# A change to a kernel

A Trainium2 kernel in Tile. Each change is traced through the code before it is run; then its result is given, and at the end why.

## The inputs

From the reference program:

~~~python
kernel_name = 'mk_gnn_preln_d1_gnn_r8_08bc4e'
_drawn_inputs = setup_inputs
def setup_inputs(seed: int=0):
    np.random.seed(seed)
    _w = jnp.asarray
    def _rec_inputs():
        import jax
        import jax.numpy as jnp
        _gk = jax.random.key(seed)
        x = -0.0003713 + 1 * jax.random.normal(jax.random.fold_in(_gk, 1), (12500, 128), jnp.float32)
        _s = jax.random.randint(jax.random.fold_in(_gk, 2), (200000,), 0, 12500, jnp.int32)
        _d = jax.random.randint(jax.random.fold_in(_gk, 3), (200000,), 0, 12500, jnp.int32)
        _loop = jnp.arange(12500, dtype=jnp.int32)
        src = jnp.concatenate([_s, _d, _loop])
        dst = jnp.concatenate([_d, _s, _loop])
        _o = jnp.argsort(dst, stable=True)
        src = src[_o]
        dst = dst[_o]
        edge_attr_48 = -4.21973e-05 + 0.999841 * jax.random.normal(jax.random.fold_in(_gk, 12), (412500, 48), jnp.float32)
        return (x, src, dst, edge_attr_48)
    x, src, dst, edge_attr_48 = _rec_inputs()
    def _L0_gnn_setup():
        import jax, jax.numpy as jnp
        import numpy as np
        N_NODES = 12500
        N_EDGES = 200000
        NODE_DIM = 128
        EDGE_DIM = 48
        GLOBAL_DIM = 64
        N_GRAPHS = 64
        HIDDEN = 256
        key = jax.random.key(seed)
        ks = jax.random.split(key, 9)
        nodes = jax.random.normal(ks[0], (N_NODES, NODE_DIM), dtype=jnp.float32)
        edges = jax.random.normal(ks[1], (N_EDGES, EDGE_DIM), dtype=jnp.float32)
        edge_index = jax.random.randint(ks[2], (2, N_EDGES), 0, N_NODES, dtype=jnp.int64)
        batch = jnp.sort(jax.random.randint(ks[3], (N_NODES,), 0, N_GRAPHS, dtype=jnp.int64))
        graph_globals = jax.random.normal(ks[4], (N_GRAPHS, GLOBAL_DIM), dtype=jnp.float32)
        in_dim = NODE_DIM + EDGE_DIM + GLOBAL_DIM
        s1 = 1.0 / np.sqrt(in_dim)
        s2 = 1.0 / np.sqrt(HIDDEN)
        W1 = jax.random.uniform(ks[5], (in_dim, HIDDEN), minval=-s1, maxval=s1, dtype=jnp.float32)
        b1 = jax.random.uniform(ks[6], (HIDDEN,), minval=-s1, maxval=s1, dtype=jnp.float32)
        W2 = jax.random.uniform(ks[7], (HIDDEN, NODE_DIM), minval=-s2, maxval=s2, dtype=jnp.float32)
        b2 = jax.random.uniform(ks[8], (NODE_DIM,), minval=-s2, maxval=s2, dtype=jnp.float32)
        return {'nodes': nodes, 'edges': edges, 'edge_index': edge_index, 'batch': batch, 'graph_globals': graph_globals, 'W1': W1, 'b1': b1, 'W2': W2, 'b2': b2}
    _L0_gnn_all = _L0_gnn_setup()
    _L0_gnn_in = {k: v for k, v in _L0_gnn_all.items() if k in ('graph_globals', 'W1', 'b1', 'W2', 'b2')}
    del _L0_gnn_all
    return {'x': x, 'src': src, 'dst': dst, 'edge_attr_48': edge_attr_48, 'L0_gnn_graph_globals': _L0_gnn_in['graph_globals'], 'L0_gnn_W1': _L0_gnn_in['W1'], 'L0_gnn_b1': _L0_gnn_in['b1'], 'L0_gnn_W2': _L0_gnn_in['W2'], 'L0_gnn_b2': _L0_gnn_in['b2']}
def setup_inputs(seed=0):
    import zlib
    import numpy as np
    out = dict(_drawn_inputs(seed))
    spreads = {}
    factors = {'L0_gnn_b1': 4.149}
    for name, (base, spread) in spreads.items():
        noise = np.random.default_rng([zlib.crc32(name.encode()), seed]).standard_normal(out[name].shape)
        drawn = base * np.exp(spread * noise) if base else spread * noise
        out[name] = jnp.asarray(drawn.astype(out[name].dtype))
    for name, factor in factors.items():
        out[name] = (out[name] * factor).astype(out[name].dtype)
    return out
~~~

## The kernel

This version passes the check below. Lines that stand in the diff are not repeated here, as marked.

~~~python
from contextlib import ExitStack
import concourse.bass as bass
import concourse.tile as tile
from concourse import mybir
from concourse.bass import ds
from concourse._compat import with_exitstack
F32 = mybir.dt.float32
I32 = mybir.dt.int32
AF = mybir.ActivationFunctionType
OP = mybir.AluOpType
AX = mybir.AxisListType
DVE = mybir.EngineType.DVE
PSUM = bass.MemoryType.PSUM
P = 128
EPS = 1e-5
@with_exitstack
def kernel_body(
    ctx: ExitStack,
    tc: tile.TileContext,
    x: bass.AP,
    dst: bass.AP,
    edge_attr: bass.AP,
    graph_globals: bass.AP,
    W1: bass.AP,
    b1: bass.AP,
    W2: bass.AP,
    b2: bass.AP,
    out: bass.AP,
):
    nc = tc.nc
    N, D = x.shape
    E, DE = edge_attr.shape
    G = graph_globals.shape[1]
    H = W1.shape[1]
    NH = H // P
    HI = 64
# ... lines 37 to 65 stand in the diff
        assert N % (4 * P) % 2 == 0 and N % (4 * P) <= 2 * P
        blocks.append((0, N % (4 * P) // 2, 2))
        n0 = N % (4 * P)
    while n0 < N:
        r = 4 if N - n0 > 4 * P else 2
# ... lines 71 to 94 stand in the diff
    w2 = const.tile([P, NH, D], F32)
    b1_sb = const.tile([P, NH], F32)
# ... lines 97 to 107 stand in the diff
        k = m - m % 16
# ... lines 109 to 211 stand in the diff
            xv = xt.rearrange("p r d -> p (r d)")[:, :r * D]
            for p0, p1 in by_rows(m):
                nc.sync.dma_start(xv[p0:p1], rows_of(x, a + p0 * r, p1 - p0, r))
            xs[j] = xt
# ... lines 216 to 222 stand in the diff
                nc.vector.bn_aggr(mv[:m, q, :], st[:m, q, :])
            scale[j] = st, mv
# ... lines 225 to 237 stand in the diff
        def plus_b2(j):
            a, m, r = blocks[j]
            xb = mp.tile([P, 4, D], F32, name="xb", bufs=4)
            nc.gpsimd.tensor_tensor(xb[:m, :r], xs[j][:m, :r], b2_sb[:m, None, :].to_broadcast([m, r, D]), OP.add)
            xbs[j] = xb
        def normal(j):
            a, m, r = blocks[j]
            xn = mp.tile([P, 4, D], F32, name="xn")
            for q in range(r):
                nc.scalar.activation(xn[:m, q], xs[j][:m, q], AF.Relu,
                                     bias=shift[j][:m, q:q + 1], scale=scale[j][:m, q:q + 1])
            ht[j] = xn
        def turn(j):
            a, m, r = blocks[j]
            pt = ps_t.tile([P, 512], F32, name="pt")
            for q in range(r):
                nc.tensor.transpose(pt[:, q * m:(q + 1) * m], ht[j][:m, q], ident[:m, :m])
            ht[j] = pt
        def keep(j):
            a, m, r = blocks[j]
            hT = mp.tile([P, 4 * P], F32, name="hT")
            nc.scalar.copy(hT[:, :m * r].rearrange("d (p r) -> d r p", r=r),
                           ht[j][:, :m * r].rearrange("d (r p) -> d r p", r=r))
            ht[j] = hT
        def bank(j, h):
            n = blocks[j][1] * blocks[j][2]
            small = n <= 256
            if h == 0 or not small:
                banks[j] = ps_h.tile([P, 512], F32, name="ph")
            return n, small, banks[j][:, 256 * h * small:256 * h * small + n]
        def first_h(j):
            for h in range(NH):
                n, small, ph = bank(j, h)
# ... lines 271 to 295 stand in the diff
            for h in range(NH):
                nc.scalar.activation(hids[j][:, h, :r, :m], hids.pop((j, h)).rearrange("h (p r) -> h r p", r=r),
# ... lines 298 to 317 stand in the diff
            nc.gpsimd.dma_start(w1a[HI:K2], W1[D:D + DE])
            nc.gpsimd.dma_start(w1u, W1[D + DE:D + DE + G])
            with nc.allow_non_contiguous_dma(reason="a few hundred numbers, once"):
                nc.gpsimd.dma_start(b1_sb, b1.rearrange("(a p) -> p a", p=P))
                nc.gpsimd.dma_start(u, graph_globals[0:1].rearrange("a g -> g a"))
# ... lines 323 to 473 stand in the diff
                           skip_runtime_bounds_check_because="clamped to 0..1 on the chip")
    with tc.If(isbad >= 1):
        WA = HI
        BA = 100
        assert N % BA == 0
        with tc.tile_pool(name="any", bufs=1) as ap, tc.tile_pool(
            name="ps_any", bufs=1, space=PSUM
        ) as pp:
            lo_row = ap.tile([1, NCH + 1], I32, name="lo_row")
            hi_row = ap.tile([1, NCH + 1], I32, name="hi_row")
            nc.gpsimd.memset(aggT, 0.0)
            def limits(df, rows, c0):
                sp = ap.tile([P, 2], F32, name="sp")
                nc.vector.tensor_reduce(sp[:rows, 0:1], df, AX.X, OP.min)
                nc.vector.tensor_reduce(sp[:rows, 1:2], df, AX.X, OP.max)
                nc.vector.tensor_scalar(sp[:rows], sp[:rows], 0.0, float(N - 1), OP.max, OP.min)
                for s, row in ((0, lo_row), (1, hi_row)):
                    pr = pp.tile([1, P], F32, name="pr")
                    nc.tensor.transpose(pr[:, :rows], sp[:rows, s:s + 1], ident[:rows, :rows])
                    nc.vector.tensor_copy(row[:, c0:c0 + rows], pr[:, :rows])
                return sp
            for c0 in range(0, NCH, P):
                rows = min(P, NCH - c0)
                di = ap.tile([P, CE], I32, name="di2")
                nc.sync.dma_start(di[:rows], dst[c0 * CE:(c0 + rows) * CE].rearrange("(c e) -> c e", e=CE))
                df = ap.tile([P, CE], F32, name="df2")
                nc.vector.tensor_copy(df[:rows], di[:rows])
                sp = limits(df[:rows], rows, c0)
                nc.vector.tensor_scalar(df[:rows], df[:rows], sp[:rows, 0:1], None, OP.subtract)
                dv = df.rearrange("c (p t) -> c t p", t=T)
                for t in range(T):
                    pt = pp.tile([P, P], F32, name="pt2")
                    nc.tensor.transpose(pt[:, :rows], dv[:rows, t, :], ident[:rows, :rows])
                    nc.scalar.copy(rel[:, c0:c0 + rows, t], pt[:, :rows])
            ta = NCH * CE
            d1 = ap.tile([1, TAIL], I32, name="d1")
            nc.sync.dma_start(d1, dst[None, ta:E])
            f1 = ap.tile([1, TAIL], F32, name="f1")
            nc.vector.tensor_copy(f1, d1)
            sp = limits(f1, 1, NCH)
            nc.vector.tensor_scalar(f1, f1, sp[0:1, 0:1], None, OP.subtract)
            for t in range(T):
                pt = pp.tile([P, P], F32, name="pt2")
                nc.tensor.transpose(pt[:TP, :1], f1.rearrange("c (p t) -> c t p", t=T)[:, t, :], ident[:1, :1])
                nc.scalar.copy(relt[:TP, t:t + 1], pt[:TP, :1])
            def windows(e, r_view, c, k):
                lo, hi = [nc.values_load(row[0:1, c], min_val=0, max_val=N - 1,
                                         skip_runtime_bounds_check_because="clamped to 0..N-1 on the chip")
                          for row in (lo_row, hi_row)]
                r = ap.tile([P, T], F32, name="r")
                nc.vector.tensor_scalar(r[:k], r_view, float(WA), None, OP.add)
                with tc.For_i(lo, hi + 1, WA) as at:
# ... lines 526 to 532 stand in the diff
                        nc.tensor.matmul(ps, e[:k, t * DE:(t + 1) * DE], oh[:k, t, :],
                                         start=(t == 0), stop=(t == T - 1))
                    to = aggT[:DE, ds(at + BEFORE, WA)]
                    nc.vector.tensor_tensor(to, to, ps, OP.add)
            with tc.For_i(0, NCH, 1) as c:
# ... lines 538 to 546 stand in the diff
                st = ap.tile([P, 6], F32, name="st2")
                mv = ap.tile([P, 2], F32, name="mv2")
                sc = ap.tile([P, 1], F32, name="sc2")
                sh = ap.tile([P, 1], F32, name="sh2")
                nc.vector.bn_stats(st[:BA], xt[:BA])
                nc.vector.bn_aggr(mv[:BA], st[:BA])
                nc.scalar.activation(sc[:BA], mv[:BA, 1:2], AF.Sqrt, bias=eps[:BA])
                nc.vector.reciprocal(sc[:BA], sc[:BA])
                nc.vector.scalar_tensor_tensor(sh[:BA], mv[:BA, 0:1], -1.0, sc[:BA], OP.mult, OP.mult)
                xn = ap.tile([P, D], F32, name="xn2")
                nc.scalar.activation(xn[:BA], xt[:BA], AF.Relu, bias=sh[:BA], scale=sc[:BA])
                pt = pp.tile([P, P], F32, name="pt2")
                nc.tensor.transpose(pt[:, :BA], xn[:BA], ident[:BA, :BA])
# ... lines 560 to 566 stand in the diff
                    nc.tensor.matmul(ph, w1h[:, h * P:(h + 1) * P], hT, start=True, stop=False)
                    nc.tensor.matmul(ph, w1a[:DE, h * P:(h + 1) * P], ag[:DE], start=False, stop=True)
                    nc.scalar.activation(hid[:, h], ph, AF.Relu, bias=bias[:, h:h + 1])
                po = pp.tile([P, D], F32, name="po2")
                for h in range(NH):
                    nc.tensor.matmul(po[:BA], hid[:, h], w2[:, h], start=(h == 0), stop=(h == NH - 1))
                ot = ap.tile([P, D], F32, name="ot2")
                nc.vector.tensor_tensor(ot[:BA], po[:BA], xt[:BA], OP.add)
                nc.vector.tensor_tensor(ot[:BA], ot[:BA], b2_sb[:BA], OP.add)
                nc.sync.dma_start(out[ds(a, BA)], ot[:BA])
_INS = ["x", "dst", "edge_attr_48", "L0_gnn_graph_globals", "L0_gnn_W1", "L0_gnn_b1", "L0_gnn_W2", "L0_gnn_b2"]
_OUTS = [((12500, 128), "float32")]
def kernel(**inputs):
    import numpy as _np
    import concourse.bacc as _bacc
    import concourse.tile as _tile
    from concourse import mybir as _mybir
    from concourse.bass_utils import run_bass_kernel_spmd as _run
    nc = _bacc.Bacc("TRN2", target_bir_lowering=False, num_devices=1)
    arrays, args = {}, []
    for name in _INS:
        a = _np.ascontiguousarray(inputs[name])
        arrays[f"in_{name}_dram"] = a
        args.append(nc.dram_tensor(f"in_{name}_dram", a.shape, _mybir.dt.from_np(a.dtype), kind="ExternalInput").ap())
    for i, (shape, dtype) in enumerate(_OUTS):
        dt = _mybir.dt.from_np(_np.dtype(dtype))
        args.append(nc.dram_tensor(f"out_{i}_dram", shape, dt, kind="ExternalOutput").ap())
    with _tile.TileContext(nc) as tc:
        kernel_body(tc, *args)
    r = _run(nc, [arrays], core_ids=[0])
    got = tuple(r.results[0][f"out_{i}_dram"] for i in range(len(_OUTS)))
    return got[0]
~~~

## The check

Each version is built for the chip and then run in the instruction-level simulator with its race detector on. The run must end, and the outputs must be finite and agree with the reference within bounds. A version can fail by a data race, a semaphore race, a deadlock, NaN or inf, wrong values, a read of memory that it has not written, or a refusal by the build. The simulator fills memory that was never written with NaN and refuses most reads of bytes that still belong to an earlier tile. Tile gives a tile its slot at its first write; tiles of one tag take their slots in the order in which the code first writes them, while other ready work may be reordered; a deadlock over slots is found when the kernel is built.

## Change 1, to the kernel above

~~~diff
--- before.py
+++ after.py
@@ -37,29 +37,31 @@
     K2 = HI + DE
     T = 6
     CE = P * T
-    CG = 3
-    GE = CG * CE
     W = 32
-    BEFORE, STEP = 40, 24
-    WG = STEP * (CG - 1) + W
+    CH = P // W
+    CS = 2 * CH
+    ES = CS * CE
+    BEFORE, SECOND, WP = 118, 102, 116
+    WG = SECOND + WP
     NCH = E // CE
-    NGF = NCH // CG
+    NSF = NCH // CS
     TAIL = E - NCH * CE
-    assert NCH % CG == 0 and TAIL % T == 0 and 0 < TAIL
+    NS = NSF + 1
+    assert NCH == NSF * CS + 1 and TAIL % T == 0 and 0 < TAIL
     TP = TAIL // T
-    NG = NGF + 1
     PER = 11
-    SPAN = GE * N * PER // E
+    SPAN = ES * N * PER // E
     EACH = -(-SPAN // PER)
-    NGP = -(-NG // PER) * PER
-    HALF = GE * N // (2 * E)
+    NSP = -(-NS // PER) * PER
+    HALF = (2 * CH + 1) * CE * N // (2 * E)
+    LAST = (2 * NCH - 1) * CE * N // (2 * E)
     SLACK = 47
-    def centre(g):
-        return SPAN * (g // PER) + EACH * (g % PER) + HALF
-    def low(g):
-        return max(0, min(N - 1, centre(g) - SLACK))
-    def high(g):
-        return max(0, min(N - 1, centre(g) + SLACK))
+    def centre(s):
+        return SPAN * (s // PER) + EACH * (s % PER) + HALF if s < NSF else LAST
+    def low(s):
+        return max(0, min(N - 1, centre(s) - SLACK))
+    def high(s):
+        return max(0, min(N - 1, centre(s) + SLACK))
     blocks = []
     n0 = 0
     if N % (4 * P):
@@ -71,24 +73,23 @@
         blocks.append((n0, P, r))
         n0 += r * P
     NBL = len(blocks)
-    NS = NG // 2
-    assert NG % 2 == 0
-    ready = [max(g for g in range(NG) if low(g) - BEFORE < a + m * r) // 2 for a, m, r in blocks]
-    parts = [(0, 30)]
+    ready = [max(s for s in range(NS) if low(s) - BEFORE < a + m * r) for a, m, r in blocks]
+    parts = [(0, 4 * CS)]
     while parts[-1][0] + parts[-1][1] < NCH:
         c0 = parts[-1][0] + parts[-1][1]
-        parts.append((c0, min(126, NCH - c0)))
+        parts.append((c0, min(P, NCH - c0)))
     const = ctx.enter_context(tc.tile_pool(name="const", bufs=1))
     rel = const.tile([P, NCH, T], F32)
     relt = const.tile([P, T], F32)
-    aggT = const.tile([DE, N + BEFORE + HI], F32)
-    at_i = const.tile([1, NGP], I32)
+    aggT = const.tile([HI + DE, N + WG], F32)
+    at_i = const.tile([1, NSP], I32)
     bad = const.tile([1, 1], I32)
     ident = const.tile([P, P], F32)
-    iota = const.tile([P, HI], F32)
-    ones = const.tile([P, 1], F32)
+    iota = const.tile([P, P], F32)
+    ones = const.tile([P, P], F32)
     eps = const.tile([P, 1], F32)
     over = const.tile([P, 1], F32)
+    overp = const.tile([P, 1], F32)
     w1h = const.tile([D, H], F32)
     w1a = const.tile([P, H], F32)
     w1u = const.tile([G, H], F32)
@@ -97,11 +98,11 @@
     u = const.tile([G, 1], F32)
     b2_sb = const.tile([P, D], F32)
     bias = const.tile([P, NH], F32)
-    def load_edges(e, c0, n):
+    def load_edges(e, c, n):
         nc.sync.dma_start(
-            e[:, :n], edge_attr[c0 * CE:(c0 + n) * CE].rearrange("(c p t) d -> p c (t d)", p=P, t=T))
+            e[:, :n], edge_attr[c * CE:(c + n) * CE].rearrange("(c p t) d -> p c (t d)", p=P, t=T))
     def load_tail(e):
-        nc.sync.dma_start(e[:TP, 0], edge_attr[NCH * CE:E].rearrange("(p t) d -> p (t d)", t=T))
+        nc.sync.dma_start(e[:TP], edge_attr[NCH * CE:E].rearrange("(p t) d -> p (t d)", t=T))
     def rows_of(ap, a, m, r):
         return ap[a:a + m * r].rearrange("(p r) d -> p (r d)", r=r)
     def by_rows(m):
@@ -109,103 +110,167 @@
         return [(0, k)] + ([(k, m)] if k < m else [])
     fast = ExitStack()
     with fast:
-        ep = fast.enter_context(tc.tile_pool(name="edges", bufs=14))
-        ohp = fast.enter_context(tc.tile_pool(name="oh", bufs=4))
+        ep = fast.enter_context(tc.tile_pool(name="edges", bufs=22))
+        ohp = fast.enter_context(tc.tile_pool(name="oh", bufs=3))
         dp = fast.enter_context(tc.tile_pool(name="dst", bufs=2))
         xp = fast.enter_context(tc.tile_pool(name="x", bufs=4))
         mp = fast.enter_context(tc.tile_pool(name="mlp", bufs=2))
-        ps_agg = fast.enter_context(tc.tile_pool(name="ps_agg", bufs=1, space=PSUM))
+        ps_agg = fast.enter_context(tc.tile_pool(name="ps_agg", bufs=2, space=PSUM))
+        ps_p = fast.enter_context(tc.tile_pool(name="ps_p", bufs=2, space=PSUM))
         ps_t = fast.enter_context(tc.tile_pool(name="ps_t", bufs=1, space=PSUM))
         ps_h = fast.enter_context(tc.tile_pool(name="ps_h", bufs=2, space=PSUM))
         ps_o = fast.enter_context(tc.tile_pool(name="ps_o", bufs=1, space=PSUM))
         one = fast.enter_context(tc.tile_pool(name="once", bufs=1))
-        NACC = 4
-        acc = [ps_agg.tile([P, 512], F32, name=f"ps{i}") for i in range(NACC)]
-        NCK = 2 * len(parts) + 2
+        NCK = 4 * len(parts) + 2
         chk = one.tile([P, NCK + 1], F32)
-        offrow = one.tile([1, 126], F32)
-        off = one.tile([126, 1], F32)
-        mids = one.tile([1, NGP], I32)
-        cen = one.tile([1, NGP], F32)
-        dev = one.tile([1, NGP], F32)
-        devc = one.tile([1, NGP], F32)
-        edges, onehots, xs, scale, shift, xbs, ht, hids, pos, outs = ({} for _ in range(10))
-        banks, dsts, reps = {}, {}, {}
+        cen = one.tile([1, NSP], F32)
+        dev = one.tile([1, NSP], F32)
+        devc = one.tile([1, NSP], F32)
+        pos = one.tile([P, NS, 2], F32)
+        wcol = one.tile([P, 2], F32)
+        wi = one.tile([P, 1], I32)
+        perm = one.tile([P, CH, P // CH], F32)
+        quarter = one.tile([P, CH], F32)
+        same_c = one.tile([P, CH, W], F32)
+        same_h = one.tile([P, P // CH], F32)
+        NSB = 3
+        sums = [one.tile([P, 2, P], F32, name=f"sums{i}") for i in range(NSB)]
+        edges, onehots, places, banks_s, banks_p = ({} for _ in range(5))
+        xs, scale, shift, xbs, ht, hids, pos_o, outs, banks, dsts = ({} for _ in range(10))
         def load_dst(i):
             c0, rows = parts[i]
-            di = dp.tile([126, CE], I32, name="di")
-            md = dp.tile([126, 1], I32, name="md")
-            with nc.allow_non_contiguous_dma(reason="one number a row"):
-                nc.sync.dma_start(
-                    md[:rows],
-                    dst[c0 * CE:(c0 + rows) * CE].rearrange("(g e) -> g e", e=GE)[:, GE // 2:GE // 2 + 1]
-                    .to_broadcast([rows // CG, CG]))
+            di = dp.tile([P, CE], I32, name="di")
             nc.sync.dma_start(di[:rows], dst[c0 * CE:(c0 + rows) * CE].rearrange("(c e) -> c e", e=CE))
-            dsts[i] = di, md
+            dsts[i] = di
         def shift_dst(i):
             c0, rows = parts[i]
-            di, md = dsts[i]
-            sub = dp.tile([126, 1], F32, name="sub")
-            nc.vector.tensor_tensor(sub[:rows], md[:rows], off[:rows], OP.add)
-            df = dp.tile([126, CE], F32, name="df")
+            di = dsts[i]
+            sub = dp.tile([P, 1], F32, name="sub")
+            mid = dp.tile([P, 1], F32, name="mid")
+            nc.vector.tensor_scalar(sub[:rows], di[:rows, CE // 2:CE // 2 + 1], float(-W // 2), None, OP.add)
+            df = dp.tile([P, CE], F32, name="df")
             nc.vector.tensor_scalar(df[:rows], di[:rows], sub[:rows], None, OP.subtract)
-            dsts[i] = df
+            nc.vector.tensor_scalar(mid[:rows], sub[:rows], float(W // 2), None, OP.add)
+            dsts[i] = df, mid
+        def middles(i):
+            c0, rows = parts[i]
+            n = rows // CS
+            s0 = c0 // CS
+            mid = dsts[i][1]
+            a = dp.tile([P, P // CH], F32, name="own")
+            nc.vector.tensor_scalar(a[:rows, :2 * n], same_h[:rows, :2 * n], mid[:rows], None, OP.mult)
+            b = dp.tile([P, P // CS, 2], F32, name="ref")
+            nc.vector.tensor_scalar(
+                b[:rows, :n], perm[:rows, 0].rearrange("k (s h) -> k s h", h=2)[:, :n, 1:2].to_broadcast([rows, n, 2]),
+                mid[:rows], -1.0, OP.mult, OP.mult)
+            pt = ps_t.tile([P, 512], F32, name="pt")
+            nc.tensor.matmul(pt[:, :2 * n], same_c[:rows].rearrange("k c w -> k (c w)"), a[:rows, :2 * n],
+                             start=True, stop=False, skip_group_check=True)
+            nc.tensor.matmul(pt[:, :2 * n], ones[:rows], b[:rows, :n].rearrange("k s h -> k (s h)"),
+                             start=False, stop=True, skip_group_check=True)
+            row = P
+            nc.tensor.matmul(pt[0:1, row:row + n], mid[:rows],
+                             perm[:rows, 0].rearrange("k (s h) -> k s h", h=2)[:, :n, 1], start=False, stop=True,
+                             skip_group_check=True)
+            m = n
+            if i == len(parts) - 1:
+                nc.tensor.matmul(pt[0:1, row + n:row + n + 1], mid[:rows], perm[:rows, 0, 2 * n:2 * n + 1],
+                                 start=False, stop=True, skip_group_check=True)
+                m = n + 1
+            nc.vector.tensor_tensor(pos[:, s0:s0 + n], pt[:, :2 * n].rearrange("p (s h) -> p s h", h=2),
+                                    wcol[:, None, :].to_broadcast([P, n, 2]), OP.add)
+            r = slice(s0, s0 + m)
+            mf = dp.tile([1, P], F32, name="mf")
+            nc.vector.tensor_tensor(dev[:, r], pt[0:1, row:row + m], cen[:, r], OP.subtract)
+            nc.vector.tensor_scalar(devc[:, r], dev[:, r], float(-SLACK), float(SLACK), OP.max, OP.min)
+            nc.vector.tensor_tensor(mf[:, :m], devc[:, r], cen[:, r], OP.add)
+            nc.vector.tensor_scalar(at_i[:, r], mf[:, :m], 0.0, float(N - 1), OP.max, OP.min)
         def spread_dst(i, h):
             c0, rows = parts[i]
-            dv = dsts[i].rearrange("c (p t) -> c t p", t=T)
-            pt = ps_t.tile([P, 512], F32, name="pt")
+            dv = dsts[i][0].rearrange("c (p t) -> c t p", t=T)
+            pool, name = (ps_o, "po") if h and not i else (ps_t, "pt")
+            pt = pool.tile([P, 512], F32, name=name)
             for t in range(3):
                 nc.tensor.transpose(pt[:, t * rows:(t + 1) * rows], dv[:rows, 3 * h + t, :], ident[:rows, :rows])
             nc.scalar.copy(
                 rel[:, c0:c0 + rows, 3 * h:3 * h + 3].rearrange("p c t -> p t c"),
                 pt[:, :3 * rows].rearrange("p (t c) -> p t c", t=3))
-        def outside(v, n, m, col):
+        def outside(v, n, m, col, most=over):
             sc = mp.tile([P, CE], F32, name="sc")
             nc.scalar.activation(sc[:n, :m], v, AF.Relu, scale=-1.0, accum_out=chk[:n, col:col + 1])
-            nc.scalar.activation(sc[:n, :m], v, AF.Relu, bias=over[:n], accum_out=chk[:n, col + 1:col + 2])
+            nc.scalar.activation(sc[:n, :m], v, AF.Relu, bias=most[:n], accum_out=chk[:n, col + 1:col + 2])
         def check_dst(i):
-            rows = parts[i][1]
-            outside(dsts[i][:rows], rows, CE, 2 * i)
-        def load(g):
-            e = ep.tile([P, CG, T * DE], F32, name="e")
-            if g < NGF:
-                load_edges(e, g * CG, CG)
+            c0, rows = parts[i]
+            outside(dsts[i][0][:rows], rows, CE, 4 * i)
+            n, s0 = rows // CS, c0 // CS
+            outside(pos[:, s0:s0 + n].rearrange("p s h -> p (s h)"), P, 2 * n, 4 * i + 2, overp)
+        def load(s):
+            es = []
+            for c in range(0, CS if s < NSF else 2, 2):
+                e = ep.tile([P, 2, T * DE], F32, name="e")
+                if s < NSF:
+                    load_edges(e, s * CS + c, 2)
+                else:
+                    load_edges(e, s * CS, 1)
+                    load_tail(e[:, 1])
+                es += [e[:, 0], e[:, 1]]
+            edges[s] = es
+        def onehot(s):
+            oh = ohp.tile([P, CS * T, W], F32, name="oh")
+            def compare(k, a, b, r):
+                nc.vector.tensor_tensor(
+                    oh[:k, a:b], iota[:k, None, :W].to_broadcast([k, b - a, W]),
+                    r[:, :, None].to_broadcast([k, b - a, W]), OP.is_equal)
+            def chunks(a, b):
+                compare(P, a * T, b * T, rel[:, s * CS + a:s * CS + b, :].rearrange("p c t -> p (c t)"))
+            if s == NSF:
+                chunks(0, 1)
+                compare(TP, T, 2 * T, relt[:TP])
+            elif s < 2:
+                chunks(0, CH)
+                chunks(CH, CS)
             else:
-                load_tail(e)
-            edges[g] = e
-        def onehot(s):
-            oh = ohp.tile([P, 2, CG * T, W], F32, name="oh")
-            n = 2 * CG if 2 * s + 1 < NGF else CG
-            def compare(to, k, m, r):
-                nc.vector.tensor_tensor(
-                    to, iota[:k, None, :W].to_broadcast([k, m, W]), r[:, :, None].to_broadcast([k, m, W]), OP.is_equal)
-            compare(oh.rearrange("p g n w -> p (g n) w")[:, :n * T], P, n * T,
-                    rel[:, 2 * s * CG:2 * s * CG + n, :].rearrange("p c t -> p (c t)"))
-            if n == CG:
-                compare(oh[:TP, 1, :T], TP, T, relt[:TP])
+                chunks(0, CS)
             onehots[s] = oh
         def aggregate(s):
-            es, oh, ps = (edges.pop(2 * s), edges.pop(2 * s + 1)), onehots.pop(s), acc[s % NACC]
-            for i in range(CG * T):
-                c, t = i // T, i % T
-                for h in range(2):
-                    if 2 * s + h < NGF:
-                        k, at, last = P, STEP * c, CG * T
-                    else:
-                        k, at, last = TP, STEP, T
-                    if i < last:
+            es, oh = edges.pop(s), onehots.pop(s)
+            ps = ps_agg.tile([P, 512], F32, name="ps")[:, :2 * DE].rearrange("p (h f) -> p h f", h=2)
+            banks_s[s] = ps
+            whole = s < NSF
+            for h in range(2) if whole else (1,):
+                for t in range(T):
+                    for q in range(CH) if whole else range(2):
+                        c = CH * h + q if whole else q
+                        k = P if whole or not q else TP
                         nc.tensor.matmul(
-                            ps[HI * h:HI * h + DE, at:at + W], es[h][:k, c, t * DE:(t + 1) * DE], oh[:k, h, i, :],
-                            start=(i == 0), stop=(i == last - 1), skip_group_check=True)
+                            ps[W * q:W * (q + 1), h], oh[:k, c * T + t], es[c][:k, t * DE:(t + 1) * DE],
+                            start=(t == 0 and (h == 0 or not whole)), stop=(t == T - 1), skip_group_check=True)
+        def keep_sums(s):
+            h = slice(0, 2) if s < NSF else slice(1, 2)
+            k = P if s < NSF else 2 * W
+            to = sums[s % NSB].rearrange("p h (u f) -> p h u f", u=2)[:k, h, :, :DE]
+            ps = banks_s.pop(s)
+            nc.scalar.copy(to, ps[:k, h, None, :].to_broadcast([k, h.stop - h.start, 2, DE]))
+        def place_columns(s):
+            po = ohp.tile([P, 2, WP], F32, name="place")
+            nc.vector.tensor_tensor(po, iota[:, None, :WP].to_broadcast([P, 2, WP]),
+                                    pos[:, s, :, None].to_broadcast([P, 2, WP]), OP.is_equal)
+            places[s] = po
+        def place(s):
+            banks_p[s] = pp = ps_p.tile([P, 512], F32, name="pp")
+            po = places.pop(s)
+            whole = s < NSF
+            k = P if whole else 2 * W
+            for h in range(2) if whole else (1,):
+                nc.tensor.matmul(pp[:HI + DE, SECOND * h:SECOND * h + WP], sums[s % NSB][:k, h, :HI + DE], po[:k, h],
+                                 start=(h == 0 or not whole), stop=(h == 1), skip_group_check=True)
         def add(s):
-            for h in range(2):
-                g = 2 * s + h
-                _, v = nc.values_load_multi_w_load_instructions(
-                    at_i[0:1, g:g + 1], engines=[DVE], min_val=low(g), max_val=high(g),
-                    skip_runtime_bounds_check_because="clamped to these on the chip")
-                a, w = (0, WG) if g < NGF else (STEP, W)
-                to = aggT[:DE, ds(v[0] + a, w)]
-                nc.vector.tensor_tensor(to, to, acc[s % NACC][HI * h:HI * h + DE, a:a + w], OP.add)
+            _, v = nc.values_load_multi_w_load_instructions(
+                at_i[0:1, s:s + 1], engines=[DVE], min_val=low(s), max_val=high(s),
+                skip_runtime_bounds_check_because="clamped to these on the chip")
+            a = 0 if s < NSF else SECOND
+            to = aggT[:, ds(v[0] + a, WG - a)]
+            nc.vector.tensor_tensor(to, to, banks_p.pop(s)[:HI + DE, a:WG], OP.add)
         def load_x(j):
             a, m, r = blocks[j]
             xt = xp.tile([P, 4, D], F32, name="xt")
@@ -216,7 +281,7 @@
         def stats(j):
             a, m, r = blocks[j]
             st = mp.tile([P, 4, 6], F32, name="st")
-            mv = mp.tile([P, 4, 2], F32, name="mv")
+            mv = mp.tile([P, 4, 2], F32, name="mv", bufs=3)
             for q in range(r):
                 nc.vector.bn_stats(st[:m, q, :], xs[j][:m, q, :])
             for q in range(r):
@@ -225,13 +290,13 @@
         def root(j):
             a, m, r = blocks[j]
             st, mv = scale[j]
-            sc = mp.tile([P, 4], F32, name="sc4")
+            sc = mp.tile([P, 4], F32, name="sc4", bufs=3)
             nc.scalar.activation(sc[:m, :r], mv[:m, :r, 1], AF.Sqrt, bias=eps[:m])
             scale[j] = sc, mv
         def factors(j):
             a, m, r = blocks[j]
             sc, mv = scale[j]
-            sh = mp.tile([P, 4], F32, name="sh4")
+            sh = mp.tile([P, 4], F32, name="sh4", bufs=3)
             nc.vector.reciprocal(sc[:m, :r], sc[:m, :r])
             nc.vector.scalar_tensor_tensor(sh[:m, :r], mv[:m, :r, 0], -1.0, sc[:m, :r], OP.mult, OP.mult)
             scale[j], shift[j] = sc, sh
@@ -271,25 +336,16 @@
                 nc.tensor.matmul(ph, w1h[:, h * P:(h + 1) * P], ht[j][:, :n], start=(h == 0 or not small),
                                  stop=False, skip_group_check=True)
                 hids[j, h] = ph
-        def repeat(j):
-            a, m, r = blocks[j]
-            rp = mp.tile([P, 4 * P], F32, name="rp")
-            nc.scalar.copy(rp[HI:K2, :m * r], aggT[:DE, BEFORE + a:BEFORE + a + m * r])
-            reps[j] = rp
         def first_a(j):
             a, m, r = blocks[j]
             n = m * r
-            two = j in reps
             for q in range(0, n, 256):
                 w = min(256, n - q)
                 for h in range(NH):
-                    if h and two:
-                        nc.tensor.matmul(hids[j, h][:, q:q + w], w1a[HI:K2, h * P:(h + 1) * P], reps[j][HI:K2, q:q + w],
-                                         start=False, stop=True, skip_group_check=True)
-                    else:
-                        c = BEFORE + a + q
-                        nc.tensor.matmul(hids[j, h][:, q:q + w], w1a[:DE, h * P:(h + 1) * P], aggT[:DE, c:c + w],
-                                         start=False, stop=True, skip_group_check=True)
+                    c = BEFORE + a + q
+                    k = slice(0, DE) if n <= 256 else slice(HI * h, HI * h + DE)
+                    nc.tensor.matmul(hids[j, h][:, q:q + w], w1a[k, h * P:(h + 1) * P], aggT[k, c:c + w],
+                                     start=False, stop=True, skip_group_check=True)
         def relu(j):
             a, m, r = blocks[j]
             hids[j] = mp.tile([P, NH, 4, P], F32, name="hid")
@@ -298,20 +354,20 @@
                                      AF.Relu, bias=bias[:, h:h + 1])
         def second(j):
             a, m, r = blocks[j]
-            pos[j] = ps_o.tile([P, 4, D], F32, name="po")
+            pos_o[j] = ps_o.tile([P, 512], F32, name="po").rearrange("p (r d) -> p r d", r=4)
             for q in range(r):
                 for h in range(NH):
-                    nc.tensor.matmul(pos[j][:m, q], hids[j][:, h, q, :m], w2[:, h], start=(h == 0), stop=(h == NH - 1))
+                    nc.tensor.matmul(pos_o[j][:m, q], hids[j][:, h, q, :m], w2[:, h], start=(h == 0), stop=(h == NH - 1))
         def result(j):
             a, m, r = blocks[j]
             ot = mp.tile([P, 4, D], F32, name="ot", bufs=3)
-            nc.vector.tensor_tensor(ot[:m, :r], pos[j][:m, :r], xbs[j][:m, :r], OP.add)
+            nc.vector.tensor_tensor(ot[:m, :r], pos_o[j][:m, :r], xbs[j][:m, :r], OP.add)
             outs[j] = ot
         def store(j):
             a, m, r = blocks[j]
             ov = outs[j].rearrange("p r d -> p (r d)")[:, :r * D]
             for p0, p1 in by_rows(m):
-                nc.sync.dma_start(rows_of(out, a + p0 * r, p1 - p0, r), ov[p0:p1])
+                nc.gpsimd.dma_start(rows_of(out, a + p0 * r, p1 - p0, r), ov[p0:p1])
         def load_weights():
             nc.gpsimd.dma_start(w1h, W1[0:D])
             nc.gpsimd.dma_start(w1a[0:DE], W1[D:D + DE])
@@ -323,151 +379,149 @@
             nc.gpsimd.dma_start(w2, W2.rearrange("(a p) d -> p a d", p=P))
             nc.gpsimd.dma_start(b2_sb, b2[None, :].to_broadcast([P, D]))
         def bias_of_globals():
-            pb = ps_o.tile([P, 4, D], F32, name="po")
-            pv = pb.rearrange("p r d -> p (r d)")
+            pv = ps_o.tile([P, 512], F32, name="po")
             for h in range(NH):
                 nc.tensor.matmul(pv[:, h:h + 1], w1u[:, h * P:(h + 1) * P], u, start=True, stop=True)
             nc.vector.tensor_tensor(bias, pv[:, :NH], b1_sb, OP.add)
-        def places():
-            mf = one.tile([1, NGP], F32)
-            nc.vector.tensor_copy(mf, mids)
-            nc.vector.tensor_tensor(dev, mf, cen, OP.subtract)
-            nc.vector.tensor_scalar(devc, dev, float(-SLACK), float(SLACK), OP.max, OP.min)
-            nc.vector.tensor_tensor(mf, devc, cen, OP.add)
-            nc.vector.tensor_scalar(at_i, mf, 0.0, float(N - 1), OP.max, OP.min)
         def deviation():
             nc.vector.tensor_tensor(dev, dev, devc, OP.subtract)
             nc.vector.tensor_tensor(devc, dev, dev, OP.mult)
-            nc.vector.tensor_reduce(chk[0:1, NCK:NCK + 1], devc[:, :NG], AX.X, OP.max)
+            nc.vector.tensor_reduce(chk[0:1, NCK:NCK + 1], devc[:, :NS], AX.X, OP.max)
         def tail_dst():
             di = one.tile([P, T], I32)
             md = one.tile([P, 1], I32)
             ta = NCH * CE
+            at = ta - CE // 2
             with nc.allow_non_contiguous_dma(reason="84 numbers, once"):
                 nc.sync.dma_start(di[:TP], dst[ta:E].rearrange("(p t) -> p t", t=T))
-                nc.sync.dma_start(md[:TP], dst[None, ta + TAIL // 2:ta + TAIL // 2 + 1].to_broadcast([TP, 1]))
+                nc.sync.dma_start(md[:TP], dst[None, at:at + 1].to_broadcast([TP, 1]))
             sub = one.tile([P, 1], F32)
-            nc.vector.tensor_scalar(sub[:TP], md[:TP], float(STEP - BEFORE), None, OP.add)
+            nc.vector.tensor_scalar(sub[:TP], md[:TP], float(-W // 4), None, OP.add)
             nc.vector.tensor_scalar(relt[:TP], di[:TP], sub[:TP], None, OP.subtract)
-            outside(relt[:TP], TP, T, 2 * len(parts))
+            outside(relt[:TP], TP, T, 4 * len(parts))
+            nc.vector.tensor_copy(pos[:, NSF], wcol[:, 1:2].to_broadcast([P, 2]))
+            nc.vector.tensor_scalar(pos[W:2 * W, NSF], pos[W:2 * W, NSF], float(W // 4), None, OP.add)
         def verdict():
             worst = one.tile([P, 1], F32)
             nc.vector.tensor_reduce(worst, chk, AX.X, OP.max)
-            pw = ps_o.tile([P, 4, D], F32, name="po")
-            pv = pw.rearrange("p r d -> p (r d)")
-            nc.tensor.matmul(pv[0:1, :1], worst, ones, start=True, stop=True)
+            pv = ps_t.tile([P, 512], F32, name="pt")
+            nc.tensor.matmul(pv[0:1, :1], worst, ones[:, 0:1], start=True, stop=True)
             nc.vector.tensor_scalar(bad, pv[0:1, :1], 0.0, 1.0, OP.max, OP.min)
-        AHEAD = 10
+        AHEAD = 5
         EARLY = 2
+        LAG = 2
         with tc.manual_schedule():
             load_dst(0)
-            nc.gpsimd.memset(mids, 0)
-            with nc.allow_non_contiguous_dma(reason="a number a group, once"):
-                nc.scalar.dma_start(
-                    mids[:, :NGF],
-                    dst[:NGF * GE].rearrange("(a g e) -> a g e", a=1, e=GE)[:, :, GE // 2])
-                nc.scalar.dma_start(
-                    mids[:, NGF:NG], dst[None, NCH * CE + TAIL // 2:NCH * CE + TAIL // 2 + 1])
-            nc.gpsimd.iota(offrow, pattern=[[0, 42], [STEP, CG]], base=-BEFORE, channel_multiplier=0,
-                           allow_small_or_imprecise_dtypes=True)
-            nc.gpsimd.memset(ones, 1.0)
-            nc.gpsimd.memset(ident, 0.0)
+            nc.vector.memset(ident, 0.0)
+            nc.vector.memset(perm, 0.0)
+            nc.vector.memset(ones, 1.0)
             nc.gpsimd.affine_select(out=ident, in_=ident, compare_op=OP.not_equal, fill=1.0, base=0,
                                     pattern=[[-1, P]], channel_multiplier=1)
-            nc.gpsimd.iota(iota, pattern=[[1, HI]], base=0, channel_multiplier=0,
+            nc.gpsimd.iota(iota, pattern=[[1, P]], base=0, channel_multiplier=0,
                            allow_small_or_imprecise_dtypes=True)
-            nc.gpsimd.iota(cen, pattern=[[SPAN, NGP // PER], [EACH, PER]], base=HALF, channel_multiplier=0,
+            nc.gpsimd.affine_select(out=perm, in_=perm, compare_op=OP.not_equal, fill=1.0, base=0,
+                                    pattern=[[-1, CH], [-CH, P // CH]], channel_multiplier=1)
+            nc.gpsimd.iota(wi, pattern=[[0, 1]], base=0, channel_multiplier=1)
+            nc.gpsimd.iota(cen, pattern=[[SPAN, NSP // PER], [EACH, PER]], base=HALF, channel_multiplier=0,
                            allow_small_or_imprecise_dtypes=True)
+            nc.gpsimd.memset(cen[:, NSF:NS], float(LAST))
             ZN = 16
             zw = -(-aggT.shape[1] // ZN)
             def zero(i):
                 nc.gpsimd.memset(aggT[:, i * zw:min((i + 1) * zw, aggT.shape[1])], 0.0)
             zero(0)
-            nc.gpsimd.memset(eps, EPS)
-            nc.gpsimd.memset(over, float(1 - W))
-            nc.gpsimd.memset(chk, 0.0)
+            nc.vector.memset(eps, EPS)
+            nc.vector.memset(over, float(1 - W))
+            nc.vector.memset(overp, float(1 - WP))
+            nc.vector.memset(chk, 0.0)
+            for t in sums:
+                nc.vector.memset(t, 0.0)
             warm = one.tile([P, 1], F32)
             nc.scalar.activation(warm, eps, AF.Sqrt, bias=eps)
-            for ps in acc:
-                nc.vector.memset(ps[:, :WG], 0.0)
-            po = ps_o.tile([P, 4, D], F32, name="po")
-            pv = po.rearrange("p r d -> p (r d)")
-            nc.tensor.matmul(pv[:126, :1], offrow, ones[0:1], start=True, stop=True)
-            nc.vector.tensor_copy(off, pv[:126, :1])
-            for g in range(2):
-                load(g)
             shift_dst(0)
             spread_dst(0, 0)
             spread_dst(0, 1)
+            load(0)
             load_x(0)
+            load(1)
             load_dst(1)
-            for g in range(2, AHEAD):
-                load(g)
+            load(2)
+            load_x(1)
+            for s in range(3, AHEAD):
+                load(s)
             onehot(0)
-            places()
-            for g in range(1, EARLY):
-                onehot(g)
+            nc.vector.tensor_reduce(quarter, perm, AX.X, OP.add)
+            nc.vector.tensor_copy(same_c, quarter[:, :, None].to_broadcast([P, CH, W]))
+            nc.vector.tensor_reduce(same_h, perm.rearrange("k c a -> k a c"), AX.X, OP.add)
+            nc.vector.tensor_single_scalar(wi, wi, W - 1, OP.bitwise_and)
+            nc.vector.tensor_scalar(wcol[:, 0:1], wi, float(SECOND), None, OP.add)
+            nc.vector.tensor_copy(wcol[:, 1:2], wi)
+            onehot(1)
             load_weights()
-            check_dst(0)
             todo = {}
-            def at_step(g, f, *a):
-                todo.setdefault(g, []).append((f, a))
-            start = [r + 2 for r in ready]
-            start[0] += 2
-            at_step(start[0] - 1, bias_of_globals)
-            at_step(2, deviation)
+            def at(s, f, *a):
+                todo.setdefault(s, []).append((f, a))
+            start = [r + LAG + 1 for r in ready]
+            start[0] += 1
+            at(start[0] - 1, bias_of_globals)
+            at(1, middles, 0)
+            at(1, check_dst, 0)
             for i in range(1, len(parts)):
-                need = parts[i][0] // (2 * CG)
-                s0 = max(1, need - 7)
+                need = parts[i][0] // CS
+                s0 = max(1, need - 5)
                 if i > 1:
-                    at_step(max(1, need - 15), load_dst, i)
-                at_step(s0, shift_dst, i)
-                at_step(s0 + 1, spread_dst, i, 0)
-                at_step(s0 + 1, spread_dst, i, 1)
-                at_step(s0 + 2, check_dst, i)
-            at_step(NS - 20, tail_dst)
-            at_step(NS - 10, verdict)
+                    at(max(1, need - 9), load_dst, i)
+                at(s0, shift_dst, i)
+                at(s0, spread_dst, i, 0)
+                at(s0 + 1, spread_dst, i, 1)
+                at(s0 + 2, middles, i)
+                at(s0 + 3, check_dst, i)
+            at(NS - 4, deviation)
+            at(NS - 20, tail_dst)
+            at(NS - 3, verdict)
             for i in range(1, ZN):
-                at_step(max(1, (11 * i - 10) // 2), zero, i)
+                at(max(0, min(s for s in range(NS) if high(s) + WG > i * zw) - 2), zero, i)
             for j in range(NBL):
                 s = start[j]
                 last = NBL - j if j >= NBL - 2 else 0
-                n = max(0, s - 8) if not last else start[NBL - 3] - 5 + last % 2
-                if j:
-                    at_step(max(0, n - 4), load_x, j)
-                at_step(n, stats, j)
-                at_step(n + 1, root, j)
-                at_step(n + 1, factors, j)
-                at_step(n + 2, normal, j)
-                at_step(n + 2, plus_b2, j)
+                if last:
+                    s = start[NBL - 3] + 3 - last
+                if j > 1:
+                    at(s - 9, load_x, j)
+                at(s - (4 if j < 2 else 5), stats, j)
+                at(s - (3 if j < 2 else 4), root, j)
+                at(s - 3, factors, j)
+                at(s - 2, normal, j)
+                at(s - 3, plus_b2, j)
                 if not last:
-                    at_step(s - 1, turn, j)
-                    at_step(s - 1, keep, j)
-                    if blocks[j][2] == 4:
-                        at_step(s, repeat, j)
-                    at_step(s, first_h, j)
-                    at_step(s, first_a, j)
-                    at_step(s, relu, j)
-                    at_step(s + 1, second, j)
-                    at_step(s + 2, result, j)
-                    at_step(s + 3, store, j)
-            x1, x2 = NBL - 2, NBL - 1
-            for g, f, j in ((NS - 3, turn, x1), (NS - 3, keep, x1), (NS - 1, turn, x2), (NS - 1, keep, x2),
-                            (NS - 1, first_h, x1), (NS - 1, first_h, x2),
-                            (NS, first_a, x1), (NS, relu, x1), (NS + 1, first_a, x2), (NS + 1, relu, x2),
-                            (NS + 1, second, x1), (NS + 1, result, x1), (NS + 1, store, x1),
-                            (NS + 1, second, x2), (NS + 1, result, x2), (NS + 1, store, x2)):
-                at_step(g, f, j)
+                    at(s - 1, turn, j)
+                    at(s - 1, keep, j)
+                    at(s, first_h, j)
+                    at(s, first_a, j)
+                    at(s, relu, j)
+                    at(s + 1, second, j)
+                    at(s + 2, result, j)
+                    at(s + 2, store, j)
+            x1, x2, h = NBL - 2, NBL - 1, NS + LAG
+            for s, f, j in ((h - 3, turn, x1), (h - 3, keep, x1), (h - 3, turn, x2), (h - 3, keep, x2),
+                            (h - 2, first_h, x1), (h - 2, first_h, x2),
+                            (h - 1, first_a, x1), (h - 1, relu, x1), (h, first_a, x2), (h, relu, x2),
+                            (h, second, x1), (h, result, x1), (h, store, x1),
+                            (h, second, x2), (h, result, x2), (h, store, x2)):
+                at(s, f, j)
             for s in range(max(todo) + 1):
-                for g in (2 * s + AHEAD, 2 * s + AHEAD + 1):
-                    if g < NG:
-                        load(g)
+                if 0 <= s - LAG < NS:
+                    place(s - LAG)
+                    add(s - LAG)
+                if AHEAD <= s + AHEAD - 1 < NS:
+                    load(s + AHEAD - 1)
                 for f, a in todo.get(s, []):
                     f(*a)
                 if s < NS:
                     aggregate(s)
+                    keep_sums(s)
                 if 0 < s <= NS:
-                    add(s - 1)
+                    place_columns(s - 1)
                 if s + EARLY < NS:
                     onehot(s + EARLY)
     isbad = nc.values_load(bad[0:1, 0:1], min_val=0, max_val=1,
@@ -526,7 +580,7 @@
                     at = nc.s_assert_within(at, 0, N - 1, skip_runtime_bounds_check_because="at most hi")
                     nc.vector.tensor_scalar(r[:k], r[:k], float(-WA), None, OP.add)
                     oh = ap.tile([P, T, WA], F32, name="oh2")
-                    nc.vector.tensor_tensor(oh[:k], iota[:k, None, :].to_broadcast([k, T, WA]),
+                    nc.vector.tensor_tensor(oh[:k], iota[:k, None, :WA].to_broadcast([k, T, WA]),
                                             r[:k, :, None].to_broadcast([k, T, WA]), OP.is_equal)
                     ps = pp.tile([DE, WA], F32, name="ps2")
                     for t in range(T):
@@ -538,9 +592,9 @@
                 e = ap.tile([P, T * DE], F32, name="e2")
                 nc.sync.dma_start(e, edge_attr[ds(c * CE, CE)].rearrange("(p t) d -> p (t d)", t=T))
                 windows(e, rel[:, ds(c, 1), :].rearrange("p c t -> p (c t)"), ds(c, 1), P)
-            e = ap.tile([P, 1, T * DE], F32, name="e3")
+            e = ap.tile([P, T * DE], F32, name="e3")
             load_tail(e)
-            windows(e[:, 0], relt[:TP], slice(NCH, NCH + 1), TP)
+            windows(e, relt[:TP], slice(NCH, NCH + 1), TP)
             with tc.For_i(0, N, BA) as a:
                 xt = ap.tile([P, D], F32, name="xt2")
                 nc.sync.dma_start(xt[:BA], x[ds(a, BA)])
@@ -560,7 +614,7 @@
                 hT = ap.tile([P, BA], F32, name="hT2")
                 nc.scalar.copy(hT, pt[:, :BA])
                 ag = ap.tile([P, BA], F32, name="ag2")
-                nc.vector.tensor_copy(ag[:DE], aggT[:, ds(a + BEFORE, BA)])
+                nc.vector.tensor_copy(ag[:DE], aggT[:DE, ds(a + BEFORE, BA)])
                 hid = ap.tile([P, NH, BA], F32, name="hid2")
                 for h in range(NH):
                     ph = pp.tile([P, BA], F32, name="ph2")
~~~

### Trace

1. The hunks in order.
- Constants: NCH=537, CS=8, NSF=67, NS=68, TP=14, SPAN=2048, EACH=187, NSP=77, HALF=104, LAST=12485, WG=218.
- `ready`; `parts` = (0,32), (32,128), (160,128), (288,128), (416,121); `aggT` [112, 12718]; wider `iota`, `ones`; new `overp`.
- `load_edges`, `load_tail`: argument forms.
- Pools: edges 22, oh 3, `ps_agg` 2, new `ps_p` 2; new `pos`, `wcol`, `perm`, `same_c`, `same_h`, `sums`; new `middles`, `keep_sums`, `place_columns`, `place`; rewritten `aggregate`, `add`.
- `mv`, `sc4`, `sh4`: 3 slots.
- `repeat` removed; `first_a` reads `aggT` rows 0..47 or 64..111.
- `pos_o` rename; stores on gpsimd.
- The function `places()` removed; `deviation`, `tail_dst`, `verdict`, schedule.
- Fallback branch: slices `:WA`, `:DE`, shape of `e3`.

2. Space. PSUM: 2+2+1+2+1 = 8 banks; the spread into `ps_o` reuses tag "po" at [P,512]. SBUF per partition with 32-byte padding: const 70496, edges 22×2304=50688, oh 18432+2784, dst 13952, x 8192, mlp 37344, once 6080. The total is 207968 bytes against about 212,800, so it fits by about 4,800. The asserts hold: 67×8+1=537, 84%6=0.

3. Geometry in `middles`. `perm[k,c,a]`=1 where k=c+4a, so the first matmul gives mid[4a+c] on partition (c,w), and the second subtracts ref=mid[8s+4]. The true node is mid_c−16+w, and `aggT` column = node+118 = ref+col, so col = mid_c−ref+w+102. For h=0 that is `wcol[:,0]`=w+102; for h=1 the window starts at 102, so `wcol[:,1]`=w. A chunk spans about 23 nodes: h=0 runs about 9..110, h=1 about 0..101, both inside WP=116. HALF=104 matches 4.5 chunks × 23.3. The arithmetic agrees.

4. Written-bits. The Trainium skill, "PSUM — Partial Sum Buffer", states that a first matmul clears the bits of its bank over the quadrants it writes, and that a later one overwrites where the bit is clear.
- `middles`: `start=True` covers 128 partitions; the matmuls at column 128 and on find clear bits and overwrite.
- `aggregate`: each q starts at t=0, h=0 in its own quadrant; h=1 uses columns 48..95 with clear bits.
- `place`: h=0 clears four quadrants (112 rows); h=1 adds on columns 102..115 and overwrites 116..217.
No group clears another's bits.

5. Output partition 96 for q=3. The Trainium skill, "TensorE: Matmul & The Clock Gate", lists 0/32/64/96 as tile positions and has the output's start partition pick the column tile. The operand is legal on that reading.

6. Row tiles in `first_a`. For n=512, rows 0..47 go to the h=0 bank and rows 64..111 to the h=1 bank, which `bank` allocates separately. For n≤256 both halves share a bank, and `slice(0, DE)` keeps them on one row tile. `aggT` rows 64..111 are filled through the u=1 copy in `keep_sums`; `sums` columns 48..63 are zero from `nc.vector.memset(t, 0.0)`.

7. Slots by hand. `ready` gives start = 5, 7, 9, 12, 15, 18, 20, 23, …, 59, 62, 64, 67 (j=23); the last two blocks take s=68, 69.
- edges: 20 tiles preloaded; `load(5)` at step 1 follows `aggregate(0)`; 20 live of 22.
- `xt` (4): `load_x(4)` at 6 follows `normal(0)` at 3; `load_x(25)` at 60 reuses block 21's slot, and `normal(21)` is earlier in step 60.
- `xb` (4): block 25 at 66 reuses block 21's, freed at 64.
- `hT` (2): `keep(25)` at 67 follows `first_h(23)` in the same step.
- "po" (1): second(5) 19, result(5) 20, second(6) 21.
- `sums` (3): written at s, read at s+2, rewritten at s+3.
No tag waits on a later release.

8. Producers before readers. `onehot(4)` at the end of step 2 follows `spread_dst(1,1)` in step 2. `place_columns(0)` at step 1 follows `middles(0)` in step 1; `place_columns(4)` at 5 follows `middles(1)` at 3. `add(s)` runs at s+2 and `first_a(j)` at ready+3 or later; block 24 (ready 66) reads at 69, block 25 (ready 67) at 70. `zero(i)` is issued four steps before the first `add` that can reach its columns. The last window ends at 12499+218=12717 ≤ 12718.

9. Tail. `at = ta - CE // 2` is the middle of chunk 536, the same element that `perm[:rows, 0, 30]` selects (k=120). `relt` = d−mid+8, about 17..20; `pos[32:64, 67]` = w+8 undoes the shift. `pos[:, NSF]` is written on all partitions at step 48, before `place_columns(67)`. `chk` columns 0..22 are covered by the memset.

10. What went with the removed `places()`? It wrote `dev` and `devc` over their whole width: `tensor_tensor(dev, mf, cen, …)` and `tensor_scalar(devc, dev, …)`. Both tiles are now [1, NSP] = [1, 77]. The only writers left before `deviation` are in `middles`: `dev[:, r]` and `devc[:, r]` with `r = slice(s0, s0 + m)`.
- part 0: 0..3
- part 1: 4..19
- part 2: 20..35
- part 3: 36..51
- part 4: n=15, m=16, 52..67
The prologue memsets name `ident`, `perm`, `ones`, `cen`, `aggT`, `eps`, `over`, `overp`, `chk`, `sums`; neither `dev` nor `devc` is among them. Columns 68..76 of both are never written.

11. Who reads those columns? `deviation` at step 64 keeps its first line: `nc.vector.tensor_tensor(dev, dev, devc, OP.subtract)`, with no slice, so it reads all 77 columns of both tiles. Only the third line is cut, to `devc[:, :NS]`. That cut keeps the unwritten columns out of `chk`, `bad` and the output, but the first line has already read 36 unwritten bytes of each tile. This happens on every schedule.

12. Remaining places. `at_i` columns 68..76 are also unwritten, but `add` loads only s<68. `cen` is covered by the iota over 7×11=77. The gpsimd stores move SBUF to DRAM, which is legal, and Tile orders them behind `result`. In the fallback branch `iota[:k, None, :WA]` and `aggT[:DE, …]` restore the earlier shapes.

13. Weighing. Space, slots, written-bits and geometry close, so the build is expected to succeed and the output values to be right. The one certain fault is the read of `dev[:, 68:77]` and `devc[:, 68:77]` in `deviation`. It could surface as NaN on the way, since unwritten memory holds NaN, but the unwritten read comes first. A smaller chance remains that the read is let through because nothing of it reaches the output. The forecast is a failure by a read of memory never written, at step 64.

Verdict before the run: it reads memory that it has not written, or goes out of bounds (chance of passing: 17 in 100).

### Result

The version read memory that it had not written, or went out of bounds.

~~~text
RuntimeError: Attempt to read data for sbuf tensor dev_112 (id: 27) accessed memory that's partially uninitialized
~~~

## Trying a fix

Steps 10 and 11 found this fault. The message's `dev_112` is the tile `dev`, [1, 77]; `middles` writes columns 0..67, and the unsliced first line of `deviation` reads 68..76 too. The second line reads the same columns. Both lines have to be cut to `:NS`, as the third is.

~~~diff
--- before.py
+++ after.py
@@ -385,6 +385,6 @@
             nc.vector.tensor_tensor(bias, pv[:, :NH], b1_sb, OP.add)
         def deviation():
-            nc.vector.tensor_tensor(dev, dev, devc, OP.subtract)
-            nc.vector.tensor_tensor(devc, dev, dev, OP.mult)
+            nc.vector.tensor_tensor(dev[:, :NS], dev[:, :NS], devc[:, :NS], OP.subtract)
+            nc.vector.tensor_tensor(devc[:, :NS], dev[:, :NS], dev[:, :NS], OP.mult)
             nc.vector.tensor_reduce(chk[0:1, NCK:NCK + 1], devc[:, :NS], AX.X, OP.max)
         def tail_dst():
~~~

The slices of `middles` cover 0..67 before step 64, so every element that the three lines of `deviation` now read is written. No tile, slot or count changes. The simulator had already reached this read, so the build and the first 64 steps mostly stand. What the stop may have hidden is the tail, the last two blocks, or wrong values in the placed sums; the trace found none of these at fault. Chance of passing: 82 in 100.

The patched version passed the check.

The run confirms that the partly unwritten reads in `deviation` were the only fault that this check finds; the patched version was not run on a chip. The patch cures the fault: the three lines now work on columns 0..67, all written by `middles`. It gives up no overlap and no part of the change. The cut of the multiply was not tested alone. By the code, a memset of both tiles over all 77 columns before `middles` would also make every read a written one; that was not run.

## Why change 1 failed

The simulator refuses an elementwise instruction's read, such as the subtract's, whose range is partly uninitialized, whether or not the value is used later; the rule comes from the message. Before the change `places()` protected these lines: it wrote both tiles over their full width, from `mids` (memset to 0 first) and `cen`.

Only the checker objects. By the code, the subtract and the multiply are elementwise and the reduce takes `devc[:, :NS]`, so stale columns cannot reach `chk`, `bad` or `out` on a chip (not run).

The trace in hindsight. Steps 10 and 11 decided it, and both hold.

One figure in step 9 is false: "`relt` = d−mid+8, about 17..20". The tail lies 384 to 467 edges past `at`, at 33 edges a node, so `relt` is about 20..22. That is still inside W = 32, so the window of the tail holds.

The result settles both doubts of step 13: the read is refused before any NaN is reported, although nothing of it reaches the output. The patched version differs from the failing one only in `deviation`, so its pass bears out the expectation of step 13 that the build succeeds and the values are right, in the simulator. The fallback branch of step 12 runs only when `isbad >= 1`, so for it the pass shows no more than that it builds.

To carry over. When a change replaces a whole-tile writer by writers of slices, add up the slices against the tile's padded width and check that every remaining read of that tile, sliced or not, stays inside what has been written before it; a slice on the final reduce does not cover the elementwise lines before it.
